# A change to a kernel

A Trainium2 kernel in raw Bass. Each change is traced through the code before it is run; then its result is given, and at the end why.

## The inputs

From the reference program:

~~~python
kernel_name = 'mk_xattn_seq_d2_seqx_r8_13e8ea'
~~~

The reference program's inputs, by name, type and shape:

~~~text
x: float32 [4, 256, 256]
ctx_2048: float32 [4, 512, 256]
mask_Bx1xSxS2_ff0: float32 [4, 1, 256, 512]
mask_BxS2_bf1: bool [4, 512]
L0_xattn_Wq: float32 [256, 256]
L0_xattn_bq: float32 [256]
L0_xattn_Wk: float32 [256, 64]
L0_xattn_bk: float32 [64]
L0_xattn_Wv: float32 [256, 64]
L0_xattn_bv: float32 [64]
L0_xattn_Wo: float32 [256, 256]
L0_xattn_bo: float32 [256]
L0_xattn_gamma: float32 [256]
L0_xattn_beta: float32 [256]
L1_xattn_ln1_w: float32 [256]
L1_xattn_ln1_b: float32 [256]
L1_xattn_q_w: float32 [256, 256]
L1_xattn_q_b: float32 [256]
L1_xattn_k_w: float32 [256, 256]
L1_xattn_k_b: float32 [256]
L1_xattn_v_w: float32 [256, 256]
L1_xattn_v_b: float32 [256]
L1_xattn_cproj_w: float32 [256, 256]
L1_xattn_cproj_b: float32 [256]
L1_xattn_ln2_w: float32 [256]
L1_xattn_ln2_b: float32 [256]
L1_xattn_fc_w: float32 [256, 1024]
L1_xattn_fc_b: float32 [1024]
L1_xattn_proj_w: float32 [1024, 256]
L1_xattn_proj_b: float32 [256]
~~~

## The kernel

This version passes the check below. Parts that the changes do not touch are left out, as marked.

~~~python
from contextlib import ExitStack
import numpy as np
import concourse.bass as bass
from concourse import mybir
ALU = mybir.AluOpType
ACT = mybir.ActivationFunctionType
AX = mybir.AxisListType
F32 = mybir.dt.float32
BF16 = mybir.dt.bfloat16
I32 = mybir.dt.int32
U8 = mybir.dt.uint8
B, LQ, LK, D = 4, 256, 512, 256
P = 128
QT, KT, C = LQ // P, LK // P, D // P
INNER = 4 * D
FT = INNER // P
HD = (8, 16)
NH = (32, 16)
NG = (8, 16)
KF = tuple(g * d for g, d in zip(NG, HD))
UH = 8
NU = tuple(h // UH for h in NH)
STEPS = 4
BANKS = 4
SR, TR = 3, 2
LAG = 8
PR = 3
VW = 32
Q_PART = (0, 0, 0, 1, 1, 2)
K_PART = (0, 1, 2, 0, 1, 0)
PAIRS = len(Q_PART)
PROD = tuple(PAIRS * d for d in HD)
M_ROW = 96
MASK_ROW = M_ROW + 3
HALVES, HALF = 2, 64
UG = NG[0] // HALVES
GH = NH[0] // NG[0]
H_ROWS = PROD[0]
HM_ROWS = PROD[0] + 3
BANK_ORDER = ((0, 2, 1, 3), (0, 1, 2, 3))
CS = 4
WIDE = UH * (LK + LQ)
SCALE = tuple(float(d) ** -0.5 for d in HD)
FAR = float(2.0 ** 127)
EPS = (1e-6, 1e-5, 1e-5)
GELU_CUBE = 0.044715
GELU_SCALE = 8.0 * GELU_CUBE * float(np.sqrt(2.0 / np.pi))
UNITS = [(0, b, u) for b in range(B) for u in range(NU[0])] + [(1, b, u) for b in range(B) for u in range(NU[1])]
L1_FIRST = B * NU[0]
BATCH_STEPS = NU[0] * STEPS
ALL = len(UNITS) * STEPS
LB = LAG * BANKS
SLOTS = ALL * BANKS
UNIT_SLOTS = STEPS * BANKS
BATCH_SLOTS = BATCH_STEPS * BANKS
L1_SLOT = L1_FIRST * UNIT_SLOTS
PV_AT = 1
BURST_AT, BURST = 3, 3
WARM = 18
SPACING = 6
EV_AT = 2
EVACUATE = [(STEPS * n + STEPS - 1 + LAG + 1) * BANKS + EV_AT for n in range(len(UNITS))]
LAST_PV = EVACUATE[-1]
LN_AT = (2, 7, 10)
GELU_AT = (2, 3)
MAX_AT = 3
WRITE_AT = 6
PARTS = {"k0": 4, "q0": 4, "v": 2, "k1": 4, "q1": 4, "c0": 4, "a": 1, "y": 1, "w": 4, "f": 4, "p": 8, "m": 1, "o": 1, "flag": 1}
def parts_of(n):
    return PARTS[n] if n in PARTS else PARTS[n[:2]] if n[:2] in PARTS else PARTS[n[0]]
def schedule():
    used, pieces, order = {}, {}, []
    small = [(UNIT_SLOTS * (n + 1) + MAX_AT, "m", n) for n in range(len(UNITS))]
    small += [(EVACUATE[n] + 3, "o", n) for n in range(len(UNITS))]
    small.sort()
    large = [(n, b) for b in range(B) for n in ("k0", "q0", "v0", "v1", "v2", "v3", "k1_0", "k1_1")]
    for b in range(B):
        large += [(n, b) for n in ("a0", "w0", "y1", "q1", "a1", "w1", "y2", "f0", "f1", "f2", "f3", "p0", "p1")]
    large.append(("c0", 0))
    first = [(n, 0) for n in ("k0", "q0", "v0", "v1", "v2", "v3", "k1_0", "flag")]
    for op in first:
        order.append(op)
        pieces.setdefault(-1, []).extend((*op, a) for a in range(parts_of(op[0])))
        used[op] = -1
    large = [op for op in large if op not in first]
    def ready(n, b):
        last = {0: (b + 1) * NU[0] - 1, 1: L1_FIRST + (b + 1) * NU[1] - 1}
        after = {"k0": lambda: [(("k1_1", b - 2), 10)] if b > 1 else [],
                 "q0": lambda: [(("k0", b), 0), (("q0", b - 1), 12)], "v": lambda: [(("k0", b), 0)], "k1": lambda: [(("k0", b), 0)],
                 "a0": lambda: [(("o", last[0]), 2)] + ([(("q1", b - 1), 0)] if b else []), "w0": lambda: [(("a0", b), 1)],
                 "y1": lambda: [(("w0", b), LN_AT[2] + (5 if b < B - 1 else 1))], "q1": lambda: [(("y1", b), 1)],
                 "a1": lambda: [(("o", last[1]), 2), (("f3", b - 1) if b else ("q1", B - 1), 0)], "w1": lambda: [(("a1", b), 1)],
                 "y2": lambda: [(("w1", b), LN_AT[0] + 3)], "f": lambda: [(("y2", b), 1)] + ([(("p1", b - 1), 0)] if b else []) + [((f"f{i}", b), 0) for i in range(int(n[1]))],
                 "p": lambda: [(("f3", b), 1 if b == B - 1 else GELU_AT[1] + 1)] + [((f"p{i}", b), 0) for i in range(int(n[1]))], "c0": lambda: []}
        key = n if n in after else n[:2] if n[:2] in after else n[0]
        w = BATCH_SLOTS * (b - 1)
        at = {"k0": w + 2, "q0": w + 10, "v": w + 16, "k1": w + 26 + 16 * (n == "k1_1") if b else 4, "c0": 40}.get(key, 0)
        for op, d in after[key]():
            if op not in used:
                return None
            at = max(at, used[op] + d)
        return at
    def due(n, b):
        key = n if n in ("k0", "q0", "c0") else n[:2] if n[:2] == "k1" else n[0]
        w = BATCH_SLOTS * (b - 1)
        return {"k0": w + 4, "q0": w + 16, "v": w + BATCH_SLOTS + 16, "c0": 80,
                "k1": w + 36 + 16 * (n == "k1_1") if b else 40}.get(key, (ready(n, b) or 0) + (2 if n[0] in "awy" else 16))
    bank_of, bank_free, last_bank, now = {}, [0, 0], (len(first) - 1) % 2, None
    for i, op in enumerate(first):
        bank_of[op] = i % 2
    def next_bank(busy):
        if busy is not None:
            return 1 - bank_of[busy]
        return last_bank if bank_free[last_bank] < bank_free[1 - last_bank] else 1 - last_bank
    def start(op, busy):
        nonlocal last_bank
        bank = next_bank(busy)
        bank_of[op], last_bank = bank, bank
        order.append(op)
    def finish(op, k):
        used[op] = k + 1 + (done == k)
        bank_free[bank_of[op]] = used[op] + 2
    k, cut, done = 0, -SPACING, None
    while small or large or now:
        row = pieces.setdefault(k, [])
        while small and small[0][0] <= k and (over or bank_free[next_bank(now and now[0])] <= k + 2):
            _, n, b = small.pop(0)
            start((n, b), now and now[0])
            row.append((n, b, 0))
            finish((n, b), k)
        over = k > LAST_PV
        if k < L1_SLOT + LB:
            credit = BURST - 1 * len(row) if k % BANKS == BURST_AT else 0
        else:
            credit = 1 if over else 0 if k % BANKS == PV_AT else 4
        while credit > 0:
            if now is None:
                can = [(due(*op), i, op) for i, op in enumerate(large) if ready(*op) is not None and ready(*op) <= k
                       and (op[0][:2] not in ("k0", "q0", "k1", "q1") or k >= cut + SPACING)]
                if not can or bank_free[next_bank(None)] > k and not over:
                    break
                op = min(can)[2]
                large.remove(op)
                start(op, None)
                now = [op, 0]
            op, a = now
            row.append((*op, a))
            now[1] += 1
            credit -= 0 if over else 1
            if now[1] == parts_of(op[0]):
                finish(op, k)
                done = k
                if op[0][:2] in ("k0", "q0", "k1", "q1"):
                    cut = k
                now = None
                if over:
                    break
        k += 1
    end = k + 2
    seq, place = [0, 0], {}
# ... lines 161 to 163 left out
    rank = {op: i for i, op in enumerate(order)}
    ops = sorted(((k, *op) for op, k in used.items()), key=lambda o: (o[0], rank[o[1], o[2]]))
    return ops, place, pieces, end
OPS, PLACE, PIECES, END = schedule()
AT = {(n, b): t for t, n, b in OPS}
SPLITS = [(AT[n, b], n, b) for _, n, b in OPS if n in ("k0", "q0", "k1_0", "k1_1", "q1")]
SPLIT = {(n, b): i for i, (_, n, b) in enumerate(SPLITS)}
def split_at(i):
    at = SPLITS[i][0]
    return at if at < 0 else at + 1 if at % UNIT_SLOTS <= 6 else UNIT_SLOTS * -(-at // UNIT_SLOTS)
def write_at(i):
    return max(split_at(i) + WRITE_AT + 4 * (i > 0 and split_at(i) == split_at(i - 1)), SPLITS[i][0])
def halves(i):
    return C if SPLITS[i][1][0] == "q" else 1
def ops_at(t, names=None):
    return [(n, b) for s, n, b in OPS if s == t and (names is None or n in names)]
COL = {}
for _n, _w in (("bq0", C), ("bk0", 1), ("bv0", C), ("bq1", C), ("bk1", C), ("bv1", C), ("ln1w", C), ("ln1b", C),
               ("ln2w", C), ("ln2b", C), ("fcb", FT)):
    COL[_n] = (sum(w for _, w in COL.values()), _w)
NCOL = sum(w for _, w in COL.values())
ROW = {n: i for i, n in enumerate(("bo", "gamma", "beta", "cb", "pb"))}
def build(nc, xT, x, ctxT, mask, keymask, keymaskT, Wq0, Wk0, Wv, Wo0, Wq1, Wk1, Wc1, fcw, pjw, cols, rows, eye, out):
    with ExitStack() as ctx:
        def sb(name, shape, dt=F32):
            return ctx.enter_context(nc.sbuf_tensor(name, shape, dt))
        def sem(name):
            return ctx.enter_context(nc.semaphore(name))
# ... lines 192 to 195 left out
        wq1 = sb("wq1", [P, C, D])
        wk1 = sb("wk1", [P, C, D])
        wc1 = sb("wc1", [P, C, D])
        wmlp = sb("wmlp", [P, C * INNER + FT * D])
# ... lines 200 to 202 left out
        col = sb("col", [P, NCOL])
        row = sb("row", [P, len(ROW), D])
        ident = sb("ident", [P, P])
        identb = sb("identb", [P, P], BF16)
        colq = sb("colq", [P, 2, C])
        c0 = sb("c0", [P, 2, D])
        halfm = sb("halfm", [P, QT])
        ones = sb("ones", [P, LK], BF16)
        zeros = sb("zeros", [P, LQ], BF16)
        mabs = sb("mabs", [P, 1])
        flag = sb("flag", [1, 1])
        kmrow8 = sb("kmrow8", [B, LK], U8)
        kmrow = sb("kmrow", [B, LK], BF16)
# ... lines 216 to 230 left out
        mrows = sb("mrows", [3 * 2 * UH, 2, P], BF16)
        pt = sb("pt", [P, 3, BANKS, LK])
        oT = sb("oT", [P, 2, LK])
        rec = sb("rec", [P, 2, 2, QT, 4])
# ... lines 235 to 251 left out
        sc = [ctx.enter_context(nc.psum_tensor(f"sc{i}", [P, LK], F32)) for i in range(SR)]
        stb = [ctx.enter_context(nc.psum_tensor(f"st{i}", [P, LK], F32)) for i in range(TR)]
        outp = ctx.enter_context(nc.psum_tensor("outp", [P, LK], F32))
        misc = [ctx.enter_context(nc.psum_tensor(f"misc{i}", [P, LK], F32)) for i in range(2)]
        D_ROWS = (H_ROWS, MASK_ROW + 1)
        kd = tuple(nc.dram_tensor(f"kd{l}", [B, D_ROWS[l], NG[l], LK], BF16).ap() for l in range(2))
        qd = tuple(nc.dram_tensor(f"qd{l}", [B, D_ROWS[l], NH[l], LQ], BF16).ap() for l in range(2))
        def keys0(b):
            return stack0[:, b % 2, 0:UG * LK].rearrange("p (u k) -> p u k", u=UG)
        def queries0(b):
            return stack0[:, b % 2, UG * LK:WIDE].rearrange("p (h q) -> p h q", q=LQ)
        def slot1(n):
            return (n - L1_FIRST) % CS
        def queries1(n):
            s = slot1(n)
            if s < 2:
                return qs1[:, s]
            return stack0[:, s - 2, UH * LK:WIDE].rearrange("p (h t) -> p h t", h=UH)
        def keys1(n):
            s = slot1(n)
            if s < 2:
                return ks1[:, s]
            return stack0[:, s - 2, 0:UH * LK].rearrange("p (h t) -> p h t", h=UH)
        def half_rows(half, rows):
            return slice(half * HALF, half * HALF + rows)
        def score_place(k):
            layer = UNITS[k // (2 * UH)][0]
            c = k % (2 * UH)
            half = 1 - c % HALVES if layer == 0 else 0
            h, t = divmod(c // HALVES, QT) if layer == 0 else divmod(c, QT)
            return half, h, t
        W_COUNT = (3, 1, 1, 3, 1, 2, 1)
        s_w = [sem(f"weights_in{i}") for i in range(len(W_COUNT))]
        s_mask = sem("mask_in")
        s_km = sem("keymask_in")
# ... lines 287 to 325 left out
        s_gu = sem("gelu_cubic_ready")
        s_gt = sem("gelu_tanh_ready")
        s_g = sem("gelu_ready")
        FC = tuple(f"f{i}" for i in range(FT // 2))
        def gelus(n, b):
            return b * len(FC) + int(n[1]) + 1
        def gelu_pair(i):
            return g[:, 2 * i:2 * i + 2, :].rearrange("p k q -> p (k q)")
        def full(eng, n, b):
            bank, i = PLACE[n, b]
            eng.wait_ge(s_mf[bank], i + 1)
            return misc[bank]
        def take(eng, n, b):
            bank, i = PLACE[n, b]
            if i > 0:
                eng.wait_ge(s_me[bank], i)
            return misc[bank]
        def filled(ins, n, b):
            ins.then_inc(s_mf[PLACE[n, b][0]], 1)
        def freed(ins, n, b):
            return ins.then_inc(s_me[PLACE[n, b][0]], 1)
        def emptied(eng, b, *names):
            for n in names:
                bank, i = PLACE[n, b]
                eng.wait_ge(s_me[bank], i + 1)
        class Chain:
            def __init__(self, s):
                self.s, self.k = s, 0
            def link(self, eng, ins):
                ins.then_inc(self.s, 1)
                self.k += 1
                eng.wait_ge(self.s, self.k)
        def await_(eng, s, value):
            if value > 0:
                eng.wait_ge(s, value)
        def write_count(i):
            return sum(16 * PAIRS for k in range(i % PR, i + 1, PR))
        def stack0_count(b):
            return 16 * 2 * HALVES * (b // 2 + 1)
        def max_count(n):
            return sum(16 * HALVES if UNITS[k][0] == 0 else 16 for k in range(n % 2, n + 1, 2))
        norms = sorted([(AT["w0", b], 0, 0, b) for b in range(B)] + [(AT["w0", b] + LN_AT[1], 1, 1, b) for b in range(B)]
                       + [(AT["w1", b], 0, 2, b) for b in range(B)])
        NORM = {(i, b): k for k, (_, _, i, b) in enumerate(norms)}
        centred = sorted([(AT["w1", b] + LN_AT[0], 0, "y2", b) for b in range(B)]
                         + [(AT["w0", b] + LN_AT[2], 1, "y1", b) for b in range(B)])
        ZS = {(n, b): k for k, (_, _, n, b) in enumerate(centred)}
        FIRST = 2
        def parts_made(eng, i):
            if i < FIRST:
                eng.wait_ge(s_pt0, i + 1)
            else:
                eng.wait_ge(s_pt, i - FIRST + 1)
        def split(eng, chain, i):
            _, name, b = SPLITS[i]
            s, r = i % PR, KF[0] if name == "k0" else P
            emptied(eng, b, name)
            a, p3 = pf[0:r, s, :], parts[0:r, s]
            chain.link(eng, eng.tensor_tensor(a, a, p3[:, 0], ALU.subtract))
            chain.link(eng, eng.tensor_copy(p3[:, 1], a))
            eng.tensor_tensor(p3[:, 2], a, p3[:, 1], ALU.subtract).then_inc(s_pt0 if i < FIRST else s_pt, 1)
        def write_pairs(eng, i, pairs):
            _, n, b = SPLITS[i]
            layer = int(n[1])
            d = HD[layer]
            if n[0] == "k":
                dst, part_of, width = kd[layer], K_PART, LK
                h0_, nh = (0, NG[0]) if layer == 0 else (int(n[-1]) * 8, 8)
            else:
                dst, part_of, width = qd[layer], Q_PART, LQ
                h0_, nh = 0, P // d
            n = nh * halves(i)
            for k in pairs:
                to = dst[b:b + 1, k * d:(k + 1) * d, h0_:h0_ + n, :].rearrange("o d (c h) t -> (o h) d c t", h=nh)
                eng.dma_start(to, parts[0:nh * d, i % PR, part_of[k], :].rearrange("p (c t) -> p c t", t=width)
                              ).then_inc(s_wr[i % PR], 16)
        def written(eng, *names):
            for key in names:
                i = SPLIT[key]
                eng.wait_ge(s_wr[i % PR], write_count(i))
        HIGH = tuple(tuple(k for k in range(PAIRS) if part[k] == 0) for part in (K_PART, Q_PART))
        LOW = tuple(tuple(k for k in range(PAIRS) if part[k] != 0) for part in (K_PART, Q_PART))
        def c1(n, c=0, rows=P):
            k = COL[n][0] + c
            return col[0:rows, k:k + 1]
        def rowb(n):
            return row[:, ROW[n]:ROW[n] + 1, :].to_broadcast([P, QT, D])
        block = ctx.enter_context(nc.Block())
        @block.sync
        def _(sp):
            def load_ctx(b):
                sp.dma_start(cxT[:, b % 2], ctxT[b:b + 1].rearrange("o (c p) k -> p (o c) k", p=P)).then_inc(s_ctx[b % 2], 16)
            def load_xT(b):
                sp.dma_start(xTs[:], xT[b:b + 1].rearrange("o (c p) q -> p (o c) q", p=P)).then_inc(s_xT, 16)
            def load_x(b):
                sp.dma_start(xs[:], x[b:b + 1].rearrange("o (t p) d -> p (o t) d", p=P)).then_inc(s_x, 16)
            def write(i):
                parts_made(sp, i)
                write_pairs(sp, i, range(PAIRS))
            def read0(b, u0, u1, s):
                written(sp, ("k0", b), ("q0", b))
                if b > 1:
                    sp.wait_ge(s_tf, (b - 1) * NU[0] * STEPS * BANKS)
                elif b == 0:
                    sp.wait_ge(s_dinit, 1)
                    sp.wait_ge(s_pinit, 3)
# ... lines 432 to 437 left out
            def read1(n):
# ... lines 439 to 443 left out
                if c >= CS:
                    sp.wait_ge(s_tf, (n - CS + 1) * STEPS * BANKS)
                elif c >= 2:
                    sp.wait_ge(s_tf, (B - 2 + c - 1) * BATCH_SLOTS)
                s, R = s_st1[slot1(n)], MASK_ROW + 1
                sp.dma_start(keys1(n)[0:R], kd[1][b:b + 1, 0:R, u * UH:(u + 1) * UH, :]
# ... lines 450 to 452 left out
            def max_rows(n):
                layer, b, u = UNITS[n]
                emptied(sp, n, "m")
                if layer == 1:
                    sp.wait_ge(s_sf, (n + 1) * STEPS * BANKS)
                    sp.dma_start(queries1(n)[M_ROW:M_ROW + 3], mrows[:, n % 2, :]).then_inc(s_mi[n % 2], 16)
                    return
                w = 3 * 2 * UH // HALVES
                for half in range(HALVES):
                    r = half * HALF + H_ROWS
                    sp.dma_start(queries0(b)[r:r + 3, u * GH:(u + 1) * GH, :],
                                 mrows[half * w:(half + 1) * w, n % 2, :]).then_inc(s_mi[n % 2], 16)
            def constant_rows():
                n1 = 3 * NG[1]
                sp.wait_ge(s_dinit, 1)
                sp.wait_ge(s_kmr, 1)
                sp.dma_start(kd[1][:, M_ROW:MASK_ROW].rearrange("b r h t -> (r h) b t"),
                             ones[0:n1].unsqueeze(1).to_broadcast([n1, B, LK])).then_inc(s_rows, 16)
                sp.dma_start(kd[1][:, MASK_ROW:MASK_ROW + 1].rearrange("b r h t -> b (r h) t"),
                             kmrow[:].unsqueeze(1).to_broadcast([B, NG[1], LK])).then_inc(s_rows, 16)
                sp.dma_start(qd[1][:, M_ROW:MASK_ROW].rearrange("b r h t -> (r h) b t"),
                             zeros[0:n1].unsqueeze(1).to_broadcast([n1, B, LQ])).then_inc(s_rows, 16)
                sp.dma_start(qd[1][:, MASK_ROW:MASK_ROW + 1].rearrange("b r h t -> (r h) b t"),
                             ones[0:NH[1], 0:LQ].unsqueeze(1).to_broadcast([NH[1], B, LQ])).then_inc(s_rows, 16)
            def read1_at(n):
                _, b, u = UNITS[n]
                c = n - L1_FIRST
                used = n - CS + 1 if c >= CS else (B - 2 + c - 1) * NU[0] if c >= 2 else 0
                made = max(write_at(SPLIT[key, b]) for key in ("q1", f"k1_{u}"))
                return max(used * UNIT_SLOTS + LB if used else 0, made + 8 + 2 * u)
            def read0_at(b):
                free = (b - 1) * BATCH_SLOTS + LB if b > 1 else 0
                return max(free, write_at(SPLIT["q0", b]) + 8)
            def load(i, tile, src):
                sp.dma_start(tile[:], src).then_inc(s_w[i], 16)
            load_ctx(0)
            load_xT(0)
            sp.wait_ge(s_w[6], 16 * W_COUNT[6])
            sp.wait_ge(s_w[0], 16 * W_COUNT[0])
            sp.dma_start(mk, mask.rearrange("b (t p) k -> p (b t) k", p=P)).then_inc(s_mask, 16)
            load(2, wk1, Wk1.rearrange("(c p) n -> p c n", p=P))
            for i in range(FIRST):
                sp.wait_ge(s_hi, i + 1)
                write_pairs(sp, i, HIGH[i])
            parts_made(sp, 0)
            write_pairs(sp, 0, LOW[0])
            read0(0, 0, 1, s_stu)
            read0(0, 1, UG, s_st0[0])
            load_ctx(1)
            full(sp, "q0", 0)
            load_xT(1)
            load(3, wo0, Wo0.rearrange("(c p) n -> p c n", p=P))
            load(3, wc1, Wc1.rearrange("(c p) n -> p c n", p=P))
            load(3, row, rows.to_broadcast([P, len(ROW), D]))
            load_x(0)
            load(4, wq1, Wq1.rearrange("(c p) n -> p c n", p=P))
            for i, (at, _, _) in enumerate(SPLITS):
                if at == -1 and i >= FIRST:
                    write(i)
            for k in range(END + 1):
                for n, b in ops_at(k, ("m",)):
                    max_rows(b)
                for i, (at, _, _) in enumerate(SPLITS):
                    if at >= 0 and write_at(i) == k:
                        write(i)
                for b in range(1, B):
                    if read0_at(b) == k:
                        read0(b, 0, UG, s_st0[b % 2])
                for n in range(L1_FIRST, len(UNITS)):
                    if read1_at(n) == k:
                        read1(n)
                for n, b in ops_at(k - 1) if k > 0 else ():
                    if n == "q0" and b < B - 1:
                        full(sp, n, b)
                        load_xT(b + 1)
                    if n == "k1_1" and b < B - 2:
                        full(sp, n, b)
                        load_ctx(b + 2)
                    if n == "w0" and b < B - 1:
                        emptied(sp, b, n)
                        load_x(b + 1)
                    if n[0] == "p":
                        emptied(sp, b, n)
                        t = int(n[1])
                        sp.dma_start(out[b:b + 1, t * P:(t + 1) * P].rearrange("o p d -> (o p) d"), y[:, t, :]).then_inc(s_out, 16)
                if k == (BATCH_STEPS - 2) * BANKS:
                    constant_rows()
                if k == L1_SLOT + LB:
                    sp.wait_ge(s_tf, L1_SLOT)
                    sp.dma_start(wfc, fcw.rearrange("(c p) n -> p c n", p=P)).then_inc(s_w[5], 16)
                    sp.dma_start(wpj, pjw.rearrange("(c p) n -> p c n", p=P)).then_inc(s_w[5], 16)
            sp.wait_ge(s_out, 16 * QT * B)
        @block.gpsimd
        def _(pool):
# ... lines 547 to 554 left out
            for l, n in enumerate(("bq0", "bq1")):
                k = COL[n][0]
                last = pool.tensor_scalar(colq[:, l, :], col[:, k:k + C], SCALE[l], None, ALU.mult)
            k = COL["fcb"][0]
            pool.tensor_scalar(fcbh[:], col[:, k:k + FT], 0.5, None, ALU.mult).then_inc(s_const, 1)
            def masks():
                pool.wait_ge(s_km, 32)
                setup.link(pool, pool.tensor_scalar(kmcol[:], kmcol8[:], FAR, -FAR, ALU.mult, ALU.add))
                pool.tensor_scalar(kmrow[:], kmrow8[:], FAR, -FAR, ALU.mult,
                                   ALU.add).then_inc(s_kmr, 1)
                pool.wait_ge(s_kmr, 1)
            def biases():
                for l, n in enumerate(("bv0", "bv1")):
                    for c in range(C):
                        last = pool.tensor_copy(bvb[:, l, c, :], c1(n, c).to_broadcast([P, P]))
                last.then_inc(s_const, 1)
            def split_maxima(n):
                layer, s = UNITS[n][0], n % 2
                pool.wait_ge(s_sr, (n + 1) * STEPS * BANKS)
                if n > 1:
                    emptied(pool, n - 2, "m")
                hs = HALVES if layer == 0 else 1
                p3 = mparts[:, s, :].rearrange("p (s i c) -> p i s c", s=hs, i=3)
                m, a = (t[:, s, :].rearrange("p (s c) -> p s c", s=hs) for t in (mx, mres))
                chain.link(pool, pool.tensor_copy(p3[:, 0], m))
                chain.link(pool, pool.tensor_tensor(a, m, p3[:, 0], ALU.subtract))
                chain.link(pool, pool.tensor_copy(p3[:, 1], a))
                pool.tensor_tensor(p3[:, 2], a, p3[:, 1], ALU.subtract).then_inc(s_mp, 1)
            def inv_std(b, i):
                pool.wait_ge(s_mv, NORM[i, b] + 1)
                chain.link(pool, pool.tensor_scalar(ve[:, i, :], mv[:, i, :, 1], EPS[i], None, ALU.add))
                pool.tensor_tensor(rstd[:, i, :], ve[:, i, :], halfm[:], ALU.pow).then_inc(s_rs, 1)
            def add_bias(b):
                emptied(pool, 0, "c0")
                pool.wait_ge(s_x, 16 * (b + 1))
                pool.tensor_tensor(xr[:], xs[:], c0[:, 0:1, :].to_broadcast([P, QT, D]), ALU.add).then_inc(s_xr, 1)
            def clamp(b):
                t = slice(b * QT, (b + 1) * QT)
                pool.tensor_scalar(mk[:, t], mk[:, t], -FAR, FAR, ALU.max, ALU.min).then_inc(s_mkc, 1)
            for i, (at, _, _) in enumerate(SPLITS):
                if at == -1 and i >= FIRST:
                    split(pool, chain, i)
            biases()
# ... lines 598 to 600 left out
            clamp(0)
            for k in range(END):
                if k % UNIT_SLOTS == 0 and 0 < k <= SLOTS:
                    split_maxima(k // UNIT_SLOTS - 1)
                for b in range(1, B):
                    if k == (b - 1) * BATCH_SLOTS + 2 * UNIT_SLOTS:
                        clamp(b)
                for n, b in ops_at(k):
                    if n == "w0":
                        inv_std(b, 0)
                    if n == "w1":
                        inv_std(b, 2)
                        emptied(pool, b, "w1")
                        pool.tensor_tensor(res[:, b], h1[:], row[:, ROW["pb"]:ROW["pb"] + 1, :].to_broadcast([P, QT, D]),
                                           ALU.add).then_inc(s_h1r, 1)
                for n, b in ops_at(k - LN_AT[0], ("w0",)):
                    pool.wait_ge(s_z0, b + 1)
                    chain.link(pool, pool.tensor_tensor(h0[:], z[:], rowb("gamma"), ALU.mult))
                    pool.tensor_tensor(x1[:], h0[:], rowb("beta"), ALU.add).then_inc(s_x1, 1)
                    pool.wait_ge(s_x1, b + 1)
                    pool.tensor_tensor(res[:, b], x1[:], c0[:, 1:2, :].to_broadcast([P, QT, D]),
                                       ALU.add).then_inc(s_x1r, 1)
                for n, b in ops_at(k - LN_AT[1], ("w0",)):
                    inv_std(b, 1)
                for i, (at, _, _) in enumerate(SPLITS):
                    if at >= 0 and split_at(i) == k:
                        split(pool, chain, i)
                b, at = k // (BATCH_STEPS * BANKS), k % (BATCH_STEPS * BANKS)
                if b < B and at == (BATCH_STEPS - 2) * BANKS:
                    add_bias(b)
        @block.vector
        def _(dve):
            chain = Chain(s_dve)
            dve.memset(ones[:], 1.0)
            dve.memset(zeros[:], 0.0)
            dve.memset(outp[:], 0.0)
            dve.memset(stack0[32:HALF, :, 0:UG * LK], 1.0).then_inc(s_dinit, 1)
            def find_mask():
                dve.wait_ge(s_mask, 16)
                dve.tensor_reduce(mabs[:], mk, AX.XY, ALU.max, apply_absolute_value=True).then_inc(s_fl, 1)
                m = full(dve, "flag", 0)
                freed(dve.tensor_reduce(flag[:], m[0:1, 0:P], AX.X, ALU.max), "flag", 0)
            def biases():
                m = full(dve, "c0", 0)
                for l, n in enumerate(("bo", "cb")):
                    ins = dve.tensor_tensor(c0[:, l, :], m[:, l * D:(l + 1) * D], row[:, ROW[n], :], ALU.add)
                freed(ins, "c0", 0)
            def maxima(k):
                n = k // (2 * UH)
                half, h, t = score_place(k)
                c = half * UH + h * QT + t
                if k % (2 * UH) == 0 and n > 1:
                    dve.wait_ge(s_mp, n - 1)
                dve.wait_ge(s_sf, k + 1)
                dve.tensor_reduce(mx[:, n % 2, c:c + 1], sc[k % SR][:], AX.X, ALU.max,
                                  negate=True).then_inc(s_sr, 1)
            def normalise(n):
# ... lines 658 to 673 left out
                for h in range(2):
                    ins = dve.tensor_tensor(a[:, h], v[:, h, :, :, 0:d],
                                            r[:, h].unsqueeze(3).to_broadcast([P, k, 2 * QT * UH // (4 * k), d]), ALU.mult)
                freed(ins, "o", n)
            def moments(b, i, src):
                for t in range(QT):
                    ins = dve.bn_stats(st6[:, t, :], src[:, t, :])
                chain.link(dve, ins)
                for t in range(QT):
                    ins = dve.bn_aggr(mv[:, i, t, :], st6[:, t, :])
                ins.then_inc(s_mv, 1)
            def centre(b, i, src):
                dve.wait_ge(s_rs, NORM[i, b] + 1)
                for t in range(QT):
                    ins = dve.tensor_scalar(z[:, t, :], src[:, t, :], mv[:, i, t, 0:1], rstd[:, i, t:t + 1],
                                            ALU.subtract, ALU.mult)
                return ins
            def flat(a):
                return a.rearrange("p t d -> p (t d)")
            for i in range(FIRST):
                split(dve, chain, i)
            for t in range(-1, END):
                if 0 <= t < ALL * BANKS:
                    maxima(t)
                for n, b in ops_at(t):
                    if n == "flag":
                        find_mask()
                    if n == "c0":
                        biases()
                    if n == "o":
                        normalise(b)
                    if n == "w0":
                        m = full(dve, n, b)
                        dve.wait_ge(s_xr, b + 1)
                        await_(dve, s_x1r, b)
                        freed(dve.tensor_tensor(flat(h0[:]), m[:], flat(xr[:]), ALU.add), n, b)
                        emptied(dve, b, n)
                        moments(b, 0, h0)
                    if n == "w1":
                        m = full(dve, n, b)
                        dve.wait_ge(s_x1r, B)
                        await_(dve, s_h1r, b)
                        freed(dve.tensor_tensor(flat(h1[:]), m[:], flat(res[:, b]), ALU.add), n, b)
                        emptied(dve, b, n)
                        moments(b, 2, h1)
                    if n[0] == "p":
                        m = full(dve, n, b)
                        q = int(n[1])
                        dve.wait_ge(s_h1r, b + 1)
                        await_(dve, s_out, 16 * QT * b)
                        freed(dve.tensor_tensor(y[:, q, :], m[:, 0:D], res[:, b, q, :], ALU.add), n, b)
                for n, b in ops_at(t, FC):
                    if b < B - 1:
                        i = int(n[1])
                        x, w = gelu_pair(i), u[:, i % 2, :]
                        await_(dve, s_g, gelus(n, b) - 2)
                        emptied(dve, b, n)
                        chain.link(dve, dve.tensor_tensor(w, x, x, ALU.mult))
                        dve.scalar_tensor_tensor(w, w, 1.0 / (4.0 * GELU_CUBE), x, ALU.add, ALU.mult).then_inc(s_gu, 1)
                for n, b in ops_at(t - GELU_AT[1], FC):
                    if b < B - 1:
                        i = int(n[1])
                        x, w = gelu_pair(i), u[:, i % 2, :]
                        dve.wait_ge(s_gt, gelus(n, b))
                        dve.scalar_tensor_tensor(x, w, 1.0, x, ALU.add, ALU.mult).then_inc(s_g, 1)
                for n, b in ops_at(t - LN_AT[0], ("w0", "w1")):
                    if n == "w0":
                        if b > 0:
                            full(dve, "y1", b - 1)
                        centre(b, 0, h0).then_inc(s_z0, 1)
                    if n == "w1":
                        full(dve, "y2" if b else "y1", b - 1 if b else B - 1)
                        centre(b, 2, h1).then_inc(s_z, 1)
                for n, b in ops_at(t - LN_AT[1], ("w0",)):
                    dve.wait_ge(s_x1, b + 1)
                    moments(b, 1, x1)
                for n, b in ops_at(t - LN_AT[2], ("w0",)):
                    centre(b, 1, x1).then_inc(s_z, 1)
        @block.scalar
        def _(act):
            def load(i, tile, src):
                act.dma_start(tile[:], src).then_inc(s_w[i], 16)
            act.dma_start(wk0[:, 0:C * KF[0]].rearrange("p (c n) -> p c n", c=C),
                          Wk0.rearrange("(c p) n -> p c n", p=P)).then_inc(s_w[6], 16)
            load(0, wq0, Wq0.rearrange("(c p) n -> p c n", p=P))
            load(0, col, cols)
            load(0, ident, eye)
            load(1, wv, Wv.rearrange("(c p) n -> p c n", p=P))
            act.dma_start(kmcol8[:], keymaskT).then_inc(s_km, 16)
            act.dma_start(kmrow8[:], keymask).then_inc(s_km, 16)
            def exp(k):
                s, x = k // BANKS, k % BANKS
                layer, b, _ = UNITS[s // STEPS]
                kt, j = s % STEPS, BANK_ORDER[layer][x]
                act.wait_ge(s_tf, k + 1)
                if x == 0:
                    await_(act, s_pv, s - 2)
                bias = kmcol[:, b * KT + kt:b * KT + kt + 1] if layer else 0.0
                act.activation(pt[:, s % 3, j, :], stb[k % TR][:], ACT.Exp, bias=bias).then_inc(s_ex, 1)
            def evacuate(n):
                act.wait_ge(s_pv, (n + 1) * STEPS)
                if n > 1:
                    full(act, "o", n - 2)
                act.copy(oT[:, n % 2, :], outp[:]).then_inc(s_oe, 1)
            def take_values(b, t):
                m = full(act, f"v{t}", b)
                act.copy(vs[0][:, b, t, :, 0:HD[0]], m[:, 0:KF[0]].rearrange("p (g d) -> p g d", d=HD[0]))
                ins = act.copy(vs[1][:, b, t, :, 0:HD[1]],
                               m[:, KF[0]:KF[0] + KF[1]].rearrange("p (g d) -> p g d", d=HD[1]))
                freed(ins, f"v{t}", b)
            def project(name, b):
                m = full(act, name, b)
                i = SPLIT[name, b]
                s = i % PR
                r = KF[0] if name == "k0" else P
                if i >= PR:
                    parts_made(act, i - PR)
                    act.wait_ge(s_wr[s], write_count(i - PR))
                for high, to in ((True, parts[0:r, s, 0, :]), (False, pf[0:r, s, :])):
                    if name[0] == "q":
                        l = int(name[1])
                        for c in range(C):
                            ins = act.activation(to[:, c * LQ:(c + 1) * LQ], m[:, c * LQ:(c + 1) * LQ], ACT.Identity,
                                                 bias=colq[:, l, c:c + 1], scale=SCALE[l])
                    else:
                        bias = c1("bk0", rows=r) if name == "k0" else c1("bk1", int(name[-1]))
                        ins = act.activation(to, m[0:r, :], ACT.Identity, bias=bias)
                    if high and i < FIRST:
                        ins.then_inc(s_hi, 1)
                freed(ins, name, b)
            def take_maxima(n):
                m = full(act, "m", n)[0:3 * 2 * UH, 0:P // 2].bitcast(BF16)
                s = n % 2
                if n > 1:
                    act.wait_ge(s_mi[s], max_count(n - 2))
                freed(act.copy(mrows[:, s, :], m), "m", n)
            def norm_affine(n, b, ln):
                m = full(act, n, b)
                for c in range(C):
                    ins = act.activation(fT[:, c, :], m[:, c * LQ:(c + 1) * LQ], ACT.Identity, bias=c1(ln + "b", c),
                                         scale=c1(ln + "w", c))
                freed(ins, n, b)
# ... lines 816 to 818 left out
            for t in range(-1, END):
                if t == (L1_FIRST * STEPS + LAG) * BANKS:
                    act.wait_ge(s_kmr, 1)
                if 0 <= t - LAG * BANKS < ALL * BANKS:
                    exp(t - LAG * BANKS)
                if t in EVACUATE:
                    evacuate(EVACUATE.index(t))
                for n, b in ops_at(t):
                    if (n, b) in SPLIT:
                        project(n, b)
                    if n[0] == "v":
                        take_values(b, int(n[1]))
                    if (n, b) == ("v1", 0):
                        parts_made(act, 1)
                        write_pairs(act, 1, LOW[1])
                    if (n, b) == ("v3", 0):
                        written(act, ("k0", 0), ("q0", 0))
                        for half in range(HALVES):
                            g0 = half * UG * GH
# ... lines 838 to 844 left out
                    if n == "y1":
                        norm_affine(n, b, "ln1")
                    if n == "y2":
                        norm_affine(n, b, "ln2")
                    if n[0] == "f" and n != "flag":
                        m = full(act, n, b)
                        i = int(n[1])
                        for k in range(2):
                            o, x = g[:, 2 * i + k, :], m[:, k * LQ:(k + 1) * LQ]
# ... lines 854 to 857 left out
                        freed(ins, n, b)
                for n, b in ops_at(t - GELU_AT[0], FC):
                    if b < B - 1:
                        i = int(n[1])
                        act.wait_ge(s_gu, gelus(n, b))
                        act.activation(u[:, i % 2, :], u[:, i % 2, :], ACT.Tanh, scale=GELU_SCALE).then_inc(s_gt, 1)
        @block.tensor
        def _(pe):
            def scores(s, i, add_mask):
                n = s // STEPS
                layer, b, u = UNITS[n]
                if s % STEPS == 0 and i == 0:
                    if layer == 1:
                        pe.wait_ge(s_st1[slot1(n)], 32 * ((n - L1_FIRST) // CS + 1))
                    elif n == 0:
                        pe.wait_ge(s_stu, stack0_count(0))
                    elif n == 1 or u == 0:
                        pe.wait_ge(s_st0[b % 2], stack0_count(b))
                k = s * BANKS + i
                half, h, t = score_place(k)
                await_(pe, s_sr, k - SR + 1)
# ... lines 879 to 889 left out
            def shifted(s, x, add_mask):
                n, kt = s // STEPS, s % STEPS
                layer, b, u = UNITS[n]
                if kt == 0 and x == 0:
                    pe.wait_ge(s_mi[n % 2], max_count(n))
                k = s * BANKS + x
                j = BANK_ORDER[layer][x]
                bank = stb[k % TR]
# ... lines 898 to 918 left out
            def values(s):
# ... lines 920 to 924 left out
                if kt == 0:
                    await_(pe, s_oe, n)
                    if u == 0 and layer == 0:
                        emptied(pe, b, *(f"v{t}" for t in range(KT)))
                pe.wait_ge(s_ex, (s + 1) * BANKS)
                for j in range(BANKS):
                    to = outp[VW * j:VW * j + w, :]
                    if layer == 0:
# ... lines 933 to 940 left out
            def turn(m, src):
                for c in range(C):
                    for t in range(QT):
                        ins = pe.transpose(m[:, c * LQ + t * P:c * LQ + (t + 1) * P], src[:, t, c * P:(c + 1) * P], ident[:])
                return ins
            def to_model(m, w, a):
                t, c = divmod(a, C)
                return pe.matmul(m[:, t * D:(t + 1) * D], fT[:, c, t * P:(t + 1) * P], w[:, c, :],
                                 start=c == 0, stop=c == C - 1)
            def queries(m, w, src, a):
                o, c = divmod(a, C)
                return pe.matmul(m[:, o * LQ:(o + 1) * LQ], w[:, c, o * P:(o + 1) * P], src[:, c, :],
                                 start=c == 0, stop=c == C - 1)
            def keys(m, w, b, a):
                h, c = divmod(a, C)
                h = slice(h * LQ, (h + 1) * LQ)
                return pe.matmul(m[:, h], w(c), cxT[:, b % 2, c, h], start=c == 0, stop=c == C - 1)
            def dense(n, b, a):
                m = take(pe, n, b) if a == 0 else misc[PLACE[n, b][0]]
                if n == "k0":
                    if a == 0:
                        if b == 0:
                            pe.wait_ge(s_pinit, 1)
                            pe.wait_ge(s_w[6], 16 * W_COUNT[6])
                        pe.wait_ge(s_ctx[b % 2], 16 * (b // 2 + 1))
                    ins = keys(m, lambda c: wk0[:, c * KF[0]:c * KF[0] + P], b, a)
                elif n == "q0":
                    if a == 0:
                        if b == 0:
                            pe.wait_ge(s_w[0], 16 * W_COUNT[0])
                        pe.wait_ge(s_xT, 16 * (b + 1))
                    ins = queries(m, wq0, xTs, a)
                elif n[0] == "v":
                    if b == 0 and a == 0:
                        pe.wait_ge(s_w[1], 16 * W_COUNT[1])
                    t = int(n[1])
                    ins = pe.matmul(m[:, 0:KF[0] + KF[1]], cxT[:, b % 2, a, t * P:(t + 1) * P], wv[:, a, :],
                                    start=a == 0, stop=a == C - 1)
                elif n[:2] == "k1":
                    if b == 0 and a == 0:
                        pe.wait_ge(s_w[2], 16 * W_COUNT[2])
                    o = int(n[-1])
                    ins = keys(m, lambda c: wk1[:, c, o * P:(o + 1) * P], b, a)
                elif n == "flag":
                    pe.wait_ge(s_fl, 1)
                    ins = pe.transpose(m[0:1, 0:P], mabs[:], ident[:])
                elif n == "c0":
                    if a == 0:
                        pe.wait_ge(s_const, 2)
                        pe.wait_ge(s_w[3], 16 * W_COUNT[3])
                    l, c = divmod(a, C)
                    ins = pe.matmul(m[:, l * D:(l + 1) * D], bvb[:, l, c, :], (wo0, wc1)[l][:, c, :],
                                    start=c == 0, stop=c == C - 1)
                elif n == "m":
                    if b == 0:
                        pe.wait_ge(s_eye, 1)
                    pe.wait_ge(s_mp, b + 1)
                    ins = pe.transpose(m[0:3 * 2 * UH, 0:P // 2].bitcast(BF16), mparts[:, b % 2, :], identb[:])
                elif n == "o":
                    pe.wait_ge(s_oe, b + 1)
                    for i in range(2 * QT):
                        ins = pe.transpose(m[:, i * P:(i + 1) * P], oT[:, b % 2, i * P:(i + 1) * P], ident[:])
                elif n in ("a0", "a1"):
                    layer = int(n[1])
                    first = b * NU[layer] + layer * L1_FIRST
                    for k in range(NU[layer]):
                        emptied(pe, first + k, "o")
                    ins = turn(m, att)
                elif n in ("w0", "w1"):
                    if a == 0:
                        emptied(pe, b, "a" + n[1])
                    ins = to_model(m, wo0 if n == "w0" else wc1, a)
                elif n in ("y1", "y2"):
                    pe.wait_ge(s_z, ZS[n, b] + 1)
                    ins = turn(m, z)
                elif n == "q1":
                    if a == 0:
                        if b == 0:
                            pe.wait_ge(s_w[4], 16 * W_COUNT[4])
                        emptied(pe, b, "y1")
                    ins = queries(m, wq1, fT, a)
                elif n[0] == "f":
                    if a == 0:
                        if b == 0:
# ... lines 1025 to 1030 left out
                else:
                    t = int(n[1])
                    if a == 0 and b < B - 1:
                        pe.wait_ge(s_g, (b + 1) * len(FC))
                    elif a == 0:
                        emptied(pe, b, *FC)
# ... lines 1037 to 1039 left out
            def attention(add_mask):
                for k in range(END):
                    t, i = k // BANKS, k % BANKS
                    if add_mask and k < L1_SLOT and k % BATCH_SLOTS == 0:
                        pe.wait_ge(s_mkc, k // BATCH_SLOTS + 1)
                    if t < ALL:
                        scores(t, i, add_mask)
# ... lines 1047 to 1063 left out
def kernel(**inputs):
# ... lines 1065 to 1069 left out
    def columns(v):
        return v.reshape(-1, P).T
# ... lines 1072 to 1092 left out
    args = [nc.dram_tensor(f"in_{n}", v.shape, mybir.dt.from_np(v.dtype), kind="ExternalInput").ap()
            for n, v in arrays.items()]
    out = nc.dram_tensor("out", (B, LQ, D), F32, kind="ExternalOutput").ap()
# ... lines 1096 to 1099 left out
~~~

## The check

Each version is built for the chip and then run in the instruction-level simulator with its race detector on. The run must end, and the outputs must be finite and agree with the reference within bounds. A version can fail by a data race, a semaphore race, a deadlock, NaN or inf, wrong values, a read of memory that it has not written, or a refusal by the build. The simulator fills memory that was never written with NaN and refuses most reads of bytes that still belong to an earlier tile. The race detector takes semaphore waits and drains, with what follows from them, as order. Queue order serves between TensorE's matmuls and transposes, except in the row-tile case below; on another engine it does not order a compute instruction's write after an earlier compute instruction's read, whatever the distance. It also counts as data races, when nothing orders them, two engines on one PSUM bank and 32-partition quadrant, reads included; two matmuls from different row tiles of one tiling mode into one bank and quadrant; and two Pool instructions in which different Q7 cores both read or both write the same 16 partitions, the cores being counted from each operand's start partition. A wait on an engine's compute instruction covers its earlier compute instructions. Most reads of SBUF or PSUM bytes last written under another tensor's name are refused, padding included.

## Change 1, to the kernel above

~~~diff
--- before.py
+++ after.py
@@ -61,9 +61,11 @@
 EV_AT = 2
 EVACUATE = [(STEPS * n + STEPS - 1 + LAG + 1) * BANKS + EV_AT for n in range(len(UNITS))]
 LAST_PV = EVACUATE[-1]
-LN_AT = (2, 7, 10)
+LN_AT = (3, 10, 14)
 GELU_AT = (2, 3)
+K1_AT = (16, BATCH_SLOTS + 20, 3 * BATCH_SLOTS + 4, 3 * BATCH_SLOTS + 36)
 MAX_AT = 3
+XR_AT = 8
 WRITE_AT = 6
 PARTS = {"k0": 4, "q0": 4, "v": 2, "k1": 4, "q1": 4, "c0": 4, "a": 1, "y": 1, "w": 4, "f": 4, "p": 8, "m": 1, "o": 1, "flag": 1}
 def parts_of(n):
@@ -77,7 +79,7 @@
     for b in range(B):
         large += [(n, b) for n in ("a0", "w0", "y1", "q1", "a1", "w1", "y2", "f0", "f1", "f2", "f3", "p0", "p1")]
     large.append(("c0", 0))
-    first = [(n, 0) for n in ("k0", "q0", "v0", "v1", "v2", "v3", "k1_0", "flag")]
+    first = [(n, 0) for n in ("k0", "q0", "v0", "v1", "v2", "v3", "flag")]
     for op in first:
         order.append(op)
         pieces.setdefault(-1, []).extend((*op, a) for a in range(parts_of(op[0])))
@@ -91,10 +93,11 @@
                  "y1": lambda: [(("w0", b), LN_AT[2] + (5 if b < B - 1 else 1))], "q1": lambda: [(("y1", b), 1)],
                  "a1": lambda: [(("o", last[1]), 2), (("f3", b - 1) if b else ("q1", B - 1), 0)], "w1": lambda: [(("a1", b), 1)],
                  "y2": lambda: [(("w1", b), LN_AT[0] + 3)], "f": lambda: [(("y2", b), 1)] + ([(("p1", b - 1), 0)] if b else []) + [((f"f{i}", b), 0) for i in range(int(n[1]))],
-                 "p": lambda: [(("f3", b), 1 if b == B - 1 else GELU_AT[1] + 1)] + [((f"p{i}", b), 0) for i in range(int(n[1]))], "c0": lambda: []}
+                 "p": lambda: [(("f3", b), 1 if b == B - 1 else GELU_AT[1] + 2)] + [((f"p{i}", b), 0) for i in range(int(n[1]))], "c0": lambda: []}
         key = n if n in after else n[:2] if n[:2] in after else n[0]
         w = BATCH_SLOTS * (b - 1)
-        at = {"k0": w + 2, "q0": w + 10, "v": w + 16, "k1": w + 26 + 16 * (n == "k1_1") if b else 4, "c0": 40}.get(key, 0)
+        second = 16 * (n == "k1_1")
+        at = {"k0": w + (6 if b == 1 else 2), "q0": w + 10, "v": w + 16, "k1": K1_AT[b] + second, "c0": 40}.get(key, 0)
         for op, d in after[key]():
             if op not in used:
                 return None
@@ -104,7 +107,7 @@
         key = n if n in ("k0", "q0", "c0") else n[:2] if n[:2] == "k1" else n[0]
         w = BATCH_SLOTS * (b - 1)
         return {"k0": w + 4, "q0": w + 16, "v": w + BATCH_SLOTS + 16, "c0": 80,
-                "k1": w + 36 + 16 * (n == "k1_1") if b else 40}.get(key, (ready(n, b) or 0) + (2 if n[0] in "awy" else 16))
+                "k1": K1_AT[b] + 12 + 16 * (n == "k1_1")}.get(key, (ready(n, b) or 0) + (2 if n[0] in "awy" else 16))
     bank_of, bank_free, last_bank, now = {}, [0, 0], (len(first) - 1) % 2, None
     for i, op in enumerate(first):
         bank_of[op] = i % 2
@@ -129,7 +132,9 @@
             row.append((n, b, 0))
             finish((n, b), k)
         over = k > LAST_PV
-        if k < L1_SLOT + LB:
+        if k < LB:
+            credit = 1 - len(row)
+        elif k < L1_SLOT + LB:
             credit = BURST - 1 * len(row) if k % BANKS == BURST_AT else 0
         else:
             credit = 1 if over else 0 if k % BANKS == PV_AT else 4
@@ -490,7 +495,6 @@
             sp.wait_ge(s_w[6], 16 * W_COUNT[6])
             sp.wait_ge(s_w[0], 16 * W_COUNT[0])
             sp.dma_start(mk, mask.rearrange("b (t p) k -> p (b t) k", p=P)).then_inc(s_mask, 16)
-            load(2, wk1, Wk1.rearrange("(c p) n -> p c n", p=P))
             for i in range(FIRST):
                 sp.wait_ge(s_hi, i + 1)
                 write_pairs(sp, i, HIGH[i])
@@ -501,6 +505,7 @@
             load_ctx(1)
             full(sp, "q0", 0)
             load_xT(1)
+            load(2, wk1, Wk1.rearrange("(c p) n -> p c n", p=P))
             load(3, wo0, Wo0.rearrange("(c p) n -> p c n", p=P))
             load(3, wc1, Wc1.rearrange("(c p) n -> p c n", p=P))
             load(3, row, rows.to_broadcast([P, len(ROW), D]))
@@ -625,8 +630,8 @@
                 for i, (at, _, _) in enumerate(SPLITS):
                     if at >= 0 and split_at(i) == k:
                         split(pool, chain, i)
-                b, at = k // (BATCH_STEPS * BANKS), k % (BATCH_STEPS * BANKS)
-                if b < B and at == (BATCH_STEPS - 2) * BANKS:
+                b = k // BATCH_SLOTS - 1
+                if 0 <= b < B and k % BATCH_SLOTS == XR_AT:
                     add_bias(b)
         @block.vector
         def _(dve):
~~~

### Trace

1. The hunks, in order.
 - `LN_AT` goes from (2,7,10) to (3,10,14). This shifts centre, moments and second centre on DVE and Pool (`z`, `h0`, `x1`, `mv`, `rstd`, `s_z0`, `s_x1`, `s_mv`, `s_rs`, `s_z`). `K1_AT` and `XR_AT` are new.
 - `first` loses `("k1_0", 0)`: 7 ops, so misc banks and split indices move.
 - The `p` delay gains one slot.
 - `ready` and `due` take k1 slots from `K1_AT`; k0 of batch 1 starts at 6.
 - For `k < LB`, credit is `1 - len(row)`.
 - The wk1 load (`s_w[2]`) moves behind `load_xT(1)` on sync.
 - `add_bias` (`xs`, `c0`, `xr`, `s_xr`) moves to slot 64(b+1)+8.

2. Constants: NU=(4,2), UNIT_SLOTS=16, BATCH_SLOTS=64, LB=32, L1_SLOT=256. First ops alternate banks, so flag is on bank 0 and last_bank=0. The first slots by hand:
 - k0(1) on bank 1, pieces 6..9, used 10, cut 9.
 - q0(1) needs k≥15: bank 0, pieces 15..18, used 19, cut 18.
 - m(0) at 19 on bank 1.
 - v0(1) waits for bank 0 until 21 (21,22); v1(1) at 23,24 on bank 1.
 - k1_0(0), due 28, at 25..28 on bank 0, used 29.
 - v2(1) at 29,30; v3(1) starts at 31. At 35 m(1) takes the other bank and v3 finishes.
 - k1_1(0) at 39 and 43, used 44; c0 at 43 and 47, used 48.
 An m placed inside v3 goes to `1 - bank_of[busy]`, so no accumulation group is cut on its bank. Reuse is held by `eng.wait_ge(s_me[bank], i)`.

3. Does the split ring survive the new order? SPLITS begin k0(0), q0(0), k0(1)@10, q0(1)@19, k1_0(0)@29, k1_1(0)@44. FIRST=2 still names the first two. Nothing else has at=-1, so the early Pool split and early sync `write` run zero times. split_at gives 16, 20, 32, 48; write_at gives 22, 26, 38, 54. `project` for i=3 waits `s_wr[0]` ≥ 96, filled by sync's HIGH and LOW before its loop. For i=4 it waits `s_wr[1]` ≥ 96, whose LOW part ACT itself issues at `("v1", 0)`. For i=5 it waits `s_wr[2]` ≥ 96 from slot 22. Each producer lies earlier, and `s_pt` counts i-1 in Pool order. The ring holds.

4. What went with the removed early k1_0? Pool loses `emptied(eng, b, name)` before `biases()`; ACT loses one project; sync one write. `col` was already read by Pool for `colq` above. The waits guarding `clamp(0)` are in left-out lines and untouched.

5. Can PE read wk1 before it lands, or hang on it? `pe.wait_ge(s_w[2], 16 * W_COUNT[2])` stands at a==0 for b==0, with one load and count 16. Sync reaches the load after HIGH/LOW, `read0(0)` and `full(sp, "q0", 0)`, all fed by slot -1 work. PE blocking at slot 25 feeds none of them. k0(1) at 6 and q0(1) at 15 wait for `s_ctx[1]` and `s_xT` from the same prefix. No cycle.

6. Is cxT overwritten too early? `load_ctx(b + 2)` follows `full(sp, "k1_1", b)`. For b=0 this is slot 45, after k0, all v and k1_0 of batch 0 on PE; a wait on a PE instruction covers its earlier ones. For b=1, k1_1 is at or after 100, with v(1) done at 35. k0(2) is held to used+10. k1 of batches 2 and 3 (196 to about 251) reads halves that are never reloaded. Late k1 is safe there.

7. `add_bias`: slots 72, 136, 200, 264. c0 is done at 48. w0(0): o(3) at 101, a0 about 107, w0 pieces 111 and 115, AT 116. So xr(0) at 72 precedes its use. Is `xr` overwritten at 136 while DVE still reads batch 0? Pool passes `inv_std(0, 0)` at 116, with `pool.wait_ge(s_mv, NORM[i, b] + 1)`; that increment follows DVE's add of xr. Closed. `load_x(1)` is issued at sync slot about 117, after `emptied(sp, b, n)`, and DVE had waited `s_xr`, so xs is free. For b=3, 264 precedes w0(3) near 299, and 200 and 264 follow w0(1) and w0(2) (about 180 and 244).

8. LN chain, b=0: DVE w0 116; Pool inv_std 116; DVE centre 119; Pool x1 119 after `s_z0`; DVE moments 126 after `s_x1`; Pool inv_std 126; DVE centre 130; y1 ready at 116+19=135. `norms` and `centred` are sorted with the same LN_AT entries, so count order matches DVE's slot order, with y2 before y1 in one slot as on DVE.
 For b=3 the gap is +15: w0 299, centre 313, y1 on PE 314. DVE at 313 needs scores through 313, issued before PE's slot 314; Pool's inv_std at 309 needs nothing later. No hang.

9. Reuse of z, st6 and h0 under longer spacing: w0(b+1) needs a0(b+1), which needs q1(b), hence y1(b). `full(dve, "y1", b - 1)` guards z. Rewriting st6 follows a centre that waited `s_rs`, which Pool raised after `s_mv`. Pool's new x1 follows `s_z0`, which DVE raises after centre(b-1,1). All ordered by semaphores, not by queue order.

10. Do layer 1 reads arrive before PE needs them? A `read1_at` beyond 16n could lock sync against PE.
 - b=2: w0 AT about 244, y1 at 263 or 267, q1 about 276, write 283, made+8=291. `read1_at(20)` = max(17·16+32=304, 291) = 304, below 320.
 - b=3: q1 about 317, split 320, write 326, 334. `read1_at(22)` = max(336, 334) = 336, below 352; n=23 gives 352, below 368.
 - b=0 and b=1 have at least as much room. k1_1(3) ends near 251.
 Credit per batch is about 44 pieces against 34, so nothing slips far. The margin is thin for batch 3 but positive.

11. y2 at +6 follows DVE's centre at +3. p at f3+5 follows DVE's last gelu step at +3, with `s_g` waited anyway.

12. No fault is established. The riskiest new access is Pool's xr write at its new slot, closed by the `s_mv` wait in `inv_std`. The next is late q1(3), where 336 stays under 352. Parts of `attention`, `read0`, `read1`, `schedule` and others are left out and not guessed at. The forecast is that the change passes.

Verdict before the run: it passes the check (chance of passing: 82 in 100).

### Result

The version deadlocked.

~~~text
DeadlockException: Deadlock detected!
simulate(): machine quiescent with 9 timeline(s) still parked — deadlock:
  Core 0: DVE waits for an instruction of its own.
  The program has branches, so an instruction said to be still to come may never run.
  Core 0: DVE is stuck at I-1796 (EventSemaphore, just before kernel.py:736): gelu_ready (Sem160) is 1 and must be >= 2. DVE I-1801 (TensorScalarPtr, kernel.py:743) would add 1, but comes 3 instructions after this wait, on the same engine; 10 more instructions would add to it.
  Core 0: PL is stuck at I-790 (EventSemaphore, just before kernel.py:584): scores_reduced (Sem140) is 349 and must be >= 352. DVE I-1803 (TensorReduce, kernel.py:660) would add 1, but comes 4 instructions after I-1796, where DVE is stuck; 34 more instructions would add to it.
  Core 0: PE is stuck at I-9591 (Matmult, kernel.py:891): scores_reduced (Sem140) is 349 and must be >= 350. DVE I-1803 (TensorReduce, kernel.py:660) would add 1, but comes 4 instructions after I-1796, where DVE is stuck; 34 more instructions would add to it.
  Core 0: SP is stuck at I-364 (EventSemaphore, just before kernel.py:463): misc_read0 (Sem122) is 49 and must be >= 50. ACT I-3107 (TensorCopy, kernel.py:814) would add 1, but comes 12 instructions after I-3087, where ACT is stuck; 17 more instructions would add to
~~~

## Trying a fix

DVE waits for `s_g` (`gelu_ready`) at 2 while it is 1; the missing increment is DVE's own and comes later. PE needs 350 and Pool 352 of `s_sr`, at 349, so `maxima(348)` ran and DVE stands in slot 348. SP's message is cut. In `for n, b in ops_at(t, FC)`, `f3` of batch 0 awaits `gelus(n, b) - 2` = 2. That count is the last step of `f1`, placed by `t - GELU_AT[1]` in a later loop of the slot: `f1` is at 345. Bank reuse allows distance 3. Likely `o` at 341 put `f0` at 343 and `f1` at 345, after the new `LN_AT` moved `y2` by `LN_AT[0] + 3`. The last steps must precede first steps within a slot. Swapping the loops cures this for every pair and batch, whereas shifting offsets would only move the alignment.

~~~diff
--- before.py
+++ after.py
@@ -728,4 +728,10 @@
                         await_(dve, s_out, 16 * QT * b)
                         freed(dve.tensor_tensor(y[:, q, :], m[:, 0:D], res[:, b, q, :], ALU.add), n, b)
+                for n, b in ops_at(t - GELU_AT[1], FC):
+                    if b < B - 1:
+                        i = int(n[1])
+                        x, w = gelu_pair(i), u[:, i % 2, :]
+                        dve.wait_ge(s_gt, gelus(n, b))
+                        dve.scalar_tensor_tensor(x, w, 1.0, x, ALU.add, ALU.mult).then_inc(s_g, 1)
                 for n, b in ops_at(t, FC):
                     if b < B - 1:
@@ -736,10 +742,4 @@
                         chain.link(dve, dve.tensor_tensor(w, x, x, ALU.mult))
                         dve.scalar_tensor_tensor(w, w, 1.0 / (4.0 * GELU_CUBE), x, ALU.add, ALU.mult).then_inc(s_gu, 1)
-                for n, b in ops_at(t - GELU_AT[1], FC):
-                    if b < B - 1:
-                        i = int(n[1])
-                        x, w = gelu_pair(i), u[:, i % 2, :]
-                        dve.wait_ge(s_gt, gelus(n, b))
-                        dve.scalar_tensor_tensor(x, w, 1.0, x, ALU.add, ALU.mult).then_inc(s_g, 1)
                 for n, b in ops_at(t - LN_AT[0], ("w0", "w1")):
                     if n == "w0":
~~~

At distance 3 the last step of `f1` now raises `s_g` to 2 before `f3` awaits it. Its own wait needs ACT's Tanh of two slots after `f1`, so no cycle is added. The `s_g` wait still guards `u`, and all counts keep their order. Until `LAST_PV`, `bank_free` keeps equal-parity operations at least 3 slots apart. The remaining risk is a distance of 2 after `LAST_PV`, or another fault in later batches that this deadlock hid. Chance of passing: 85 in 100.

The patched version passed the check.

The run confirms that issuing `f1`'s last step before `f3`'s wait cures the deadlock; it was not run on a chip. No wait or count is dropped, and nothing of the change is given up. "shifting offsets would only move the alignment" is too strong: a `GELU_AT[1]` distance from `f1` to `f3` in `ready` would force a gap of 4. The `f` entry there still adds none, and after `LAST_PV` the scheduler skips `bank_free`. So "cures this for every pair and batch" is too wide as a rule: the swap serves a gap of 3, and a gap of 2 would still leave the last step of `f1` in a later slot than the wait of `f3`. The floor of 3 slots on one bank also holds only for operations such as the `f` ones: an `m` or `o` may start when `bank_free` is up to `k + 2`.

## Why change 1 failed

An engine's wait on its own increment holds only if the producer is issued first. The old loop order needed a gap of at least four slots, while `bank_free` guarantees three and `ready` gives `f3` no distance from `f1`. The earlier kernel has the same loops; inferred from its pass, slot alignment protected it, not a rule. A chip would hang: the Trainium skill, on its page "PSUM — Partial Sum Buffer", calls the VectorE queue strict FIFO.

The trace in hindsight. Step 11 stopped short. Its sentences are true, but it closed the gelu stage with "p at f3+5 follows DVE's last gelu step at +3, with `s_g` waited anyway", which tests only the consumer in PE. It never tested `await_(dve, s_g, gelus(n, b) - 2)`, a wait on DVE's own work. Carrying the slot table on from o(17) through a1(0), w1(0), y2(0) to the f ops, and comparing the gap with the order of the two loops, would have been the test.

Step 8 checked `LN_AT` only inside the norms, and step 12 then ranked xr and q1(3) as the risks and wrongly forecast a pass. The slots recounted for w0(0), w0(3) and q1(3) hold. Steps 6 and 10 end the k1 work of batch 3 near 251, but there only k1_0(3) ends; k1_1(3) has its pieces at 259 and 263, which harms nothing. The patched version leaves those slots as they are.

To carry over. When a retimed schedule shifts ops, check every wait of an engine on its own later instruction: the smallest gap that occurs in the slot table must exceed the stage delay, or at least equal it where the producer is issued first within the slot.
